# A change to a kernel

A Trainium2 kernel in raw Bass. Each change is traced through the code before it is run; then its result is given, and at the end why.

## The inputs

From the reference program:

~~~python
kernel_name = 'mk_adaln_d1_jaxref_r4_58890e'
_drawn_inputs = setup_inputs
def setup_inputs(seed: int=0):
    np.random.seed(seed)
    _w = jnp.asarray
    def _L0_attn_setup():
        import jax, jax.numpy as jnp
        import numpy as np
        B, T, EMB, HEADS = (4, 512, 256, 16)
        CHUNK = EMB // HEADS
        key = jax.random.key(seed)
        kx, kq, kk, kv, ku = jax.random.split(key, 5)
        s = CHUNK ** (-0.5)
        return {'x': jax.random.normal(kx, (B, T, EMB), jnp.float32), 'Wq': jax.random.normal(kq, (CHUNK, CHUNK), jnp.float32) * s, 'Wk': jax.random.normal(kk, (CHUNK, CHUNK), jnp.float32) * s, 'Wv': jax.random.normal(kv, (CHUNK, CHUNK), jnp.float32) * s, 'Wu': jax.random.normal(ku, (EMB, EMB), jnp.float32) * EMB ** (-0.5), 'bu': jnp.zeros((EMB,), jnp.float32)}
    _L0_attn_in = _L0_attn_setup()
    def _L0_ffn_setup():
        import jax, jax.numpy as jnp
        import numpy as np
        E = 16
        K = 4
        NG = 4
        TG = 2
        SCALE = 2.5
        NORM_TOPK = True
        H = 256
        I = 128
        SH_I = I * 2
        B, S = (2, 512)
        key = jax.random.key(seed)
        ks = jax.random.split(key, 9)
        def w(k, shape, fan_in):
            return jax.random.normal(k, shape, jnp.float32) * (1.0 / np.sqrt(fan_in))
        return {'hidden_states': jax.random.normal(ks[0], (B, S, H), jnp.float32), 'gate_w': w(ks[1], (E, H), H), 'gate_bias': jnp.zeros((E,), jnp.float32), 'Wg': w(ks[2], (E, I, H), H), 'Wu': w(ks[3], (E, I, H), H), 'Wd': w(ks[4], (E, H, I), I), 'Ws_g': w(ks[5], (SH_I, H), H), 'Ws_u': w(ks[6], (SH_I, H), H), 'Ws_d': w(ks[7], (H, SH_I), SH_I)}
    _L0_ffn_in = _L0_ffn_setup()
    _L0_c = _w((lambda *s: np.random.randn(*s).astype(np.float32) * 0.05)(1, 256))
    _L0_wmod = _w((lambda *s: np.random.randn(*s).astype(np.float32) * 0.05)(256, 6 * 256) * 256 ** (-0.5))
    _d = {'L0_attn_x': _L0_attn_in['x'], 'L0_attn_Wq': _L0_attn_in['Wq'], 'L0_attn_Wk': _L0_attn_in['Wk'], 'L0_attn_Wv': _L0_attn_in['Wv'], 'L0_attn_Wu': _L0_attn_in['Wu'], 'L0_attn_bu': _L0_attn_in['bu'], 'L0_ffn_gate_w': _L0_ffn_in['gate_w'], 'L0_ffn_gate_bias': _L0_ffn_in['gate_bias'], 'L0_ffn_Wg': _L0_ffn_in['Wg'], 'L0_ffn_Wu': _L0_ffn_in['Wu'], 'L0_ffn_Wd': _L0_ffn_in['Wd'], 'L0_ffn_Ws_g': _L0_ffn_in['Ws_g'], 'L0_ffn_Ws_u': _L0_ffn_in['Ws_u'], 'L0_ffn_Ws_d': _L0_ffn_in['Ws_d'], 'L0_c': _L0_c, 'L0_wmod': _L0_wmod}
    _x0 = _d['L0_attn_x']
    _d['L0_attn_x'] = jax.random.normal(jax.random.fold_in(jax.random.key(seed), 1), (1, 4096, 256), dtype=_x0.dtype)
    del _x0
    return _d
def setup_inputs(seed=0):
    import zlib
    import numpy as np
    out = dict(_drawn_inputs(seed))
    spreads = {'L0_attn_bu': (0.0, 0.1), 'L0_ffn_gate_bias': (0.0, 0.1)}
    factors = {}
    for name, (base, spread) in spreads.items():
        noise = np.random.default_rng([zlib.crc32(name.encode()), seed]).standard_normal(out[name].shape)
        drawn = base * np.exp(spread * noise) if base else spread * noise
        out[name] = jnp.asarray(drawn.astype(out[name].dtype))
    for name, factor in factors.items():
        out[name] = (out[name] * factor).astype(out[name].dtype)
    return out
~~~

## The kernel

This version passes the check below. Parts that the changes do not touch are left out, as marked.

~~~python
import itertools
from contextlib import ExitStack
import concourse.bass as bass
from concourse import mybir
F32 = mybir.dt.float32
F32R = mybir.dt.float32r
BF16 = mybir.dt.bfloat16
I32 = mybir.dt.int32
ALU = mybir.AluOpType
ACT = mybir.ActivationFunctionType
AX_X = mybir.AxisListType.X
P = 128
T = 4096
D = 256
H = 16
C = D // H
NS = D // P
NT = T // P
BW = 512
# ... lines 20 to 32 left out
NG = 4
TG = 2
RSCALE = 2.5
I = 128
SHARED = 2
U = SHARED + E
EARLY = 4
WU = 2 * NS * I + D
EPG = E // NG
XW = D + E + NG
NTILES = (T * TG + NG * (BW - 1)) // BW
FILLS = (NG * T + BW) // P
XR = 3
ROW_ORDER = list(range(NB - 1, -1, -1))
INSIDE = NB - 2
CHAINS = ((5 * TPB, 3 * TPB), (3 * TPB, 2 * TPB), (0, 3 * TPB))
CHAIN_OF = [2, 2, 2, 1, 1, 0, 0, 0]
CHAIN_BLOCKS = [[b for b in ROW_ORDER if CHAIN_OF[b] == g] for g in range(len(CHAINS))]
KEPT = ROW_ORDER[-XR:]
# ... lines 52 to 75 left out
def prepare(nc, t, d):
    with ExitStack() as ctx:
        def sb(name, shape, dt):
            return ctx.enter_context(nc.sbuf_tensor(name, shape, dt))
        def sem(name):
            return ctx.enter_context(nc.semaphore(name))
# ... lines 82 to 123 left out
        with nc.Block() as block:
            @block.sync
            def _(sp):
# ... lines 127 to 151 left out
            def _(pool):
# ... lines 153 to 157 left out
                def select(out, op, fill, base, pattern, channels):
                    link(pool.affine_select(out=out, in_=out, compare_op=op, fill=fill, base=base,
# ... lines 160 to 191 left out
            def _(dve):
# ... lines 193 to 247 left out
                def lows(c0):
                    for c in range(c0, c0 + 2):
                        if c >= TPB * 2:
                            for ins in itertools.islice(gate_steps, 2):
# ... lines 252 to 272 left out
            def _(act):
# ... lines 274 to 305 left out
            def _(pe):
# ... lines 307 to 360 left out
                              start=True, stop=True).then_inc(s_qk, 1)
                    if s == 0:
                        values(c)
                pe.wait_ge(s_mod, 2)
                pe.matmul(modp[:, :], ones1[:, :], grow[:, :], start=True, stop=True).then_inc(s_bc, 1)
PAIRS = HG // 2
QR = 6
NP = 4
ST_BANKS = 3
S_RING = 2
K0_AT = (5, 6, 7, 13, 14, 15)
K1_AT = (18, 30, 34, 46, 50, 54)
LATE = [(b, w, h) for b in range(1, NB) for w in range(2) for h in range(2)]
NX = len(LATE)
LATE_AT = [2 + 3 * i for i in range(NX)]
def key_order(j):
    wide, narrow = list(range(TPB * j + 1)), list(range(TPB * j + 1, TPB * (j + 1)))
    if j == 0:
        return wide + narrow
    return wide[:2] + [k for pair in zip(narrow, wide[2:]) for k in pair] + wide[2 + len(narrow):]
BLOCKS = [(G, j) for G in range(NG4) for j in (range(NB) if G % 2 == 0 else range(NB - 1, -1, -1))]
STEPS = [(G, j, k) for G, j in BLOCKS for k in key_order(j)]
FIRST = [i for i, step in enumerate(STEPS) if i == 0 or STEPS[i - 1][:2] != step[:2]]
LAST = [i - 1 for i in FIRST[1:]] + [len(STEPS) - 1]
NUMBER = {gj: n for n, gj in enumerate(BLOCKS)}
PIECES = ((0, BW), (BW, 4 * BW), (4 * BW, T))
def query_start(j, k):
    return max(0, k - TPB * j) * P
def halves(s):
    c0 = query_start(*STEPS[s][1:])
    return [(max(c0, h), h + BW // 2) for h in (0, BW // 2) if c0 < h + BW // 2]
# ... lines 392 to 397 stand in the diff
ON_POOL = (4, 5, 6, 7)
SPACE = 8064
def follow_up(now, b):
    at = now + SOON[b]
    work = [(at, "PT", b), (at + 1.0, "PP", b), (at + 2.0, "VA", (b, 0)), (at + 3.0, "VA", (b, 2)), (at + 3.1, "PW", b)]
    if b not in ON_POOL:
        work += [(at + 4.0, "ND", (b, 0)), (at + 5.0, "ND", (b, 1))]
# ... lines 405 to 414 stand in the diff
    g = CHAIN_OF[b]
    if b == CHAINS[g][0] // TPB and g < 2:
        apart = 1.0 if g == 0 else 0.5
        work += [(at + 11.0, "SG", g)] + [(at + 11.5 + apart * i, "RT", (g, 3)) for i in range(12)]
        if g == 0:
            at += 23.5
            work += [(at, "CN", g)] + [(at + 0.5 + i, "RT", (g, 3)) for i in range(5)]
            at += 5.5
            work += [(at, "RD", g)]
            work += [(at + 0.5 + 0.6 * i, "SC", divmod(i + TG * CHAINS[0][0], TG)) for i in range(TG * CHAINS[0][1])]
    return work
def attention_order():
    jobs = []
    for n, (G, j) in enumerate(BLOCKS):
        own = [(n, p, r, c, BW if c < j else (r + 1) * P) for r in range(TPB) for c in range(j + 1)
               for p in range(PAIRS)]
        jobs += [(x, i == 0, i == len(own) - 1) for i, x in enumerate(own)]
    upto = [sum(PAIRS * TPB * (j + 1) for G, j in BLOCKS[:n + 1]) for n in range(len(BLOCKS))]
    marks = [(FIRST[n] - 3.0, upto[n]) for n in range(len(BLOCKS)) if n <= NB or n >= 3 * NB]
    def target(now):
        for (s0, c0), (s1, c1) in zip(marks, marks[1:]):
            if now < s1:
                return c0 + (c1 - c0) * max(0.0, now - s0) / (s1 - s0)
        return marks[-1][1]
    pieces = [(s, h) for s in range(len(STEPS)) for h in range(len(halves(s)))]
    events, turned, closed, due = [], [], [], []
    ring, sent, asked, weighed = [0], [0], [0], [0]
    def fill(times):
        i = sum({"ST": 2, "X": 1}.get(kind, 0) for kind, e in events)
        events.append(("FILL", (i, times)))
# ... lines 445 to 448 left out
    def scores(now, most=len(jobs)):
        until = sent[0] + most
        while sent[0] < min(until, len(jobs)) and target(now) >= sent[0] + 1 - 1e-6:
            x, first, last = jobs[sent[0]]
# ... lines 453 to 456 left out
            events.append(("S", (ring[0], x, first)))
            ring[0] += 1
            sent[0] += 1
# ... lines 460 to 463 left out
        before = len(events)
# ... lines 465 to 477 left out
    def project(now):
        taken = False
        while due and due[0][0] <= now and not taken:
            if due[0][1] in ON_VECTOR and target(now) - sent[0] >= 1.5 and now < len(STEPS):
                break
            _, kind, e = due.pop(0)
# ... lines 484 to 488 left out
        return taken and target(now) - sent[0] < BEHIND
# ... lines 490 to 505 left out
    for s, (G, j, k) in enumerate(STEPS):
# ... lines 507 to 527 left out
        for u, at in enumerate(LATE_AT):
            if s == at:
                events.append(("X", u))
            if s == at + 1:
                events.append(("WP", u))
            if s == at + 2:
                events.append(("WS", u))
        for u, at in enumerate(cut_at, NX):
            if s == at - 3:
                events.append(("WL", u))
            if s == at:
                events.append(("WP", u))
            if s == at + 3:
# ... lines 541 to 545 left out
        most = closing(s + 0.5)
        if not project(s + 0.5):
            scores(s + 0.5, most)
# ... lines 549 to 552 left out
        most = closing(s + 1)
        if not project(s + 1):
            scores(s + 1, most)
# ... lines 556 to 560 left out
    assert sent[0] == len(jobs) and not turned and not closed
    return events
def attend(nc, t, d):
    with ExitStack() as ctx:
        def sb(name, shape, dt):
            return ctx.enter_context(nc.sbuf_tensor(name, shape, dt))
        def sem(name):
            return ctx.enter_context(nc.semaphore("at_" + name))
# ... lines 569 to 571 left out
        rt = t["routing"]
# ... lines 573 to 581 left out
        S = [ctx.enter_context(nc.psum_tensor(f"S{i}", [P, 2, BW], F32)) for i in range(S_RING)]
# ... lines 583 to 597 left out
        for kind, e in events:
# ... lines 599 to 605 left out
            def need(name, which, value):
                if value > reached.get(name, 0):
                    reached[name] = value
                    eng.wait_ge(which, value)
# ... lines 610 to 612 left out
        with nc.Block() as block:
            @block.sync
            def _(sp):
# ... lines 616 to 622 left out
                for kind, e in events:
# ... lines 624 to 626 left out
                    elif kind == "K":
                        G, i, _ = e
# ... lines 629 to 648 left out
                    elif kind == "XL":
                        if ROW_ORDER.index(e) >= XR:
                            need(f"xo{e + XR}", rt["s_xo"][e + XR], 16)
                        load_x(sp, t, d, e)
                    elif kind == "XS":
                        need("base", rt["s_base"], ROW_ORDER.index(e) + 1)
                        sp.dma_start(d["x1"][e], x_of(t, e).rearrange("p a n -> p (a n)")).then_inc(rt["s_xo"][e], 16)
# ... lines 656 to 683 left out
                for b in ROW_ORDER[:NB - XR]:
                    need(f"xo{b}", rt["s_xo"][b], 16)
            @block.gpsimd
            def _(pool):
                need = needs(pool)
                for kind, e in events:
                    if kind == "PAD":
                        need("wl", s_wl, 16 * NX)
                        pool.memset(pad[:, 0:D + E], 0.0).then_inc(s_pad, 1)
                        pool.iota(pad[:, D + E:D + E + TPB * NG], [[P, TPB], [0, NG]], base=2 * T,
# ... lines 694 to 713 left out
                    elif kind == "PB":
                        need("ws", s_ws, 32 * (NX + 3 * U))
                        base(pool, t, *e, wcut[:, :, :].bitcast(F32))
                    elif kind == "SC":
                        pool.wait_ge(rt["s_rows"], 1)
                        scatter_tile(pool, t, d, *e)
                    elif kind == "ST" and e[1] == 1:
                        s = e[0]
                        G, j, k = STEPS[s]
                        if k >= TPB * j:
# ... lines 724 to 726 left out
                            pool.affine_select(out=tri, in_=tri, compare_op=ALU.is_ge, fill=0.0, base=0,
                                               pattern=[[0, HG], [1, P]], channel_multiplier=-1).then_inc(s_tri, 1)
            @block.tensor
            def _(pe):
# ... lines 731 to 739 left out
                for kind, e in events:
                    if kind == "S":
# ... lines 742 to 751 left out
                        out = S[slot % S_RING]
# ... lines 753 to 778 left out
                    elif kind == "FILL":
                        i, times = e
                        read(need, i - ST_BANKS)
                        for _ in range(times):
# ... lines 783 to 807 left out
                    elif kind == "MT":
# ... lines 809 to 811 left out
                        pe.transpose(S[slot % S_RING][0:HG * TPB, 0, 0:P], nm[:, n % 2, :],
                                     t["identf"][:, :]).then_inc(s_full, 1)
                    elif kind in IN_RING:
                        slot, b = e
                        need("free", s_free, slot - S_RING + 1)
                        out = S[slot % S_RING]
# ... lines 818 to 820 left out
                        elif kind == "PP":
                            need("free", s_free, slot_of["PT", b] + 1)
                            need("wus", rt["s_wus"], NS)
                            ins = project_rows(pe, t, out, t["yT"])
                        elif kind == "PX":
                            need("xn", rt["s_xn"], ROW_ORDER.index(b) + 1)
                            ins = turn_rows(pe, t, t["xe"][:, TPB * b:TPB * b + TPB, :], out)
                        elif kind == "PL":
                            b, i = b
                            need("free", s_free, slot_of["PX", b] + 1)
                            ins = logits(pe, t, out, (i, i + 1))
                        else:
                            need("mask", rt["s_mask"], b + 1)
                            ins = count_places(pe, t, b, out[:, 0, :])
                        ins.then_inc(s_full, 1)
                    elif kind == "YO":
# ... lines 837 to 839 left out
                        for i in range(TPB):
                            ins = pe.transpose(S[slot % S_RING][:, 0, i * P:(i + 1) * P],
# ... lines 842 to 844 left out
            def _(act):
                need = needs(act)
                for kind, e in events:
# ... lines 848 to 866 left out
                    elif kind == "SG":
                        need("lg", rt["s_lg"], ROW_ORDER.index(CHAINS[e][0] // TPB) + 1)
                        score = chain_scores(t, e)
                        act.activation(score, score, ACT.Exp, scale=-1.0).then_inc(rt["s_sig"], 1)
            @block.vector
            def _(dve):
# ... lines 873 to 876 left out
                for kind, e in events:
                    if kind == "S":
# ... lines 879 to 883 left out
                        dve.tensor_reduce(mx[:, n % 2, a:a + step + 1:step, c], S[slot % S_RING][:, :, 0:w],
# ... lines 885 to 891 left out
                    elif kind == "MT":
# ... lines 893 to 896 left out
                        dve.tensor_copy(mrow[:, n % 2, :], S[slot_m % S_RING][0:HG * TPB, 0, 0:P]
                                        ).then_inc(s_free, 1)
                    elif kind == "YO":
# ... lines 900 to 904 left out
                        m = S[slot_y % S_RING][:, 0, :].rearrange("p (i a c) -> p i a c", i=TPB, c=32)
# ... lines 906 to 914 left out
                    elif kind == "PT":
                        need("full", s_full, e[0] + 1)
                        dve.tensor_copy(t["yT"][:, :, :], S[e[0] % S_RING][:, :, :]).then_inc(s_free, 1)
                    elif kind == "PP":
                        need("full", s_full, e[0] + 1)
                        residual(dve, t, e[1], S[e[0] % S_RING]).then_inc(s_free, 1)
# ... lines 921 to 925 left out
                    elif kind == "PX":
                        need("full", s_full, e[0] + 1)
                        dve.tensor_copy(t["hn"][:, :, :], S[e[0] % S_RING][:, :, :]).then_inc(s_free, 1)
                    elif kind == "PL":
                        slot_l, (b, i) = e
                        need("full", s_full, slot_l + 1)
                        dve.tensor_copy(rt["scores"][:, TPB * b + i:TPB * b + i + 2, :],
                                        S[slot_l % S_RING][:, 0, i * E:(i + 2) * E].rearrange("p (i n) -> p i n", n=E)
                                        ).then_inc(s_free, 1)
                        need("free", s_free, slot_l + 1)
                        if i:
                            dve.nop().then_inc(rt["s_lg"], 1)
                    elif kind == "RT":
                        g, times = e
                        if steps is None:
                            need("sig", rt["s_sig"], g + 1)
                            dve.wait_ge(rt["s_bias"], 16)
                            steps = choose(dve, t, g, True)
                        run_chain(dve, t, steps, times)
                        rt["open"] = [steps]
                    elif kind == "CN":
                        slot_c, g = e
                        run_chain(dve, t, steps, 99)
                        need("full", s_full, slot_c + 1)
                        dve.tensor_copy(rt["counted"][:, 0:2 * CHAINS[g][1] * NG],
                                        S[slot_c % S_RING][:, 0, 0:2 * CHAINS[g][1] * NG]).then_inc(s_free, 1)
                        need("free", s_free, slot_c + 1)
                        steps = place_rows(dve, t, g, rt["counted"])
                    elif kind == "RD":
                        run_chain(dve, t, steps, 99)
                        steps, rt["open"] = None, []
                        dve.nop().then_inc(rt["s_rows"], 1)
def row_space(whole, nc, buf):
    at = [0]
    def take(n, dt=F32):
        v = buf[:, at[0]:at[0] + n].bitcast(dt)
        at[0] += n
        return v
    def sem(name):
        return whole.enter_context(nc.semaphore(name))
# ... lines 966 to 968 left out
    yT, hn = (take(NS * BW).rearrange("p (s n) -> p s n", n=BW) for _ in range(2))
# ... lines 970 to 972 left out
    rows = take(NT * TG, I32).rearrange("p (n k) -> p n k", k=TG)
# ... lines 974 to 978 left out
    r["ve"], r["rstd"] = (take(2 * TPB).rearrange("p (a i) -> p a i", a=2) for _ in range(2))
    r["half"] = take(TPB)
    assert at[0] <= SPACE
    for name in ("s_wu", "s_gw", "s_bias", "s_wus", "s_xb", "s_ve", "s_rstd", "s_xn", "s_base", "s_lg", "s_sig",
                 "s_mask", "s_route", "s_rows", "s_const", "s_norm", "s_pool", "s_half"):
# ... lines 984 to 986 left out
    return dict(routing=r, yT=yT, hn=hn, wu=wu, token=token, rows=rows, tile_g=tile_g, tile_unit=tile_unit,
                tile_row=tile_row, tile_cw=tile_cw)
def routing_space(buf):
# ... lines 990 to 994 left out
    r, at = {}, 0
    for name, n in sizes:
        r[name] = buf[:, at:at + n]
        at += n
    assert at <= EPG * BW
# ... lines 1000 to 1010 left out
def place_in_order(b):
    return ROW_ORDER.index(b)
def x_of(t, b):
    return t["routing"]["x"][place_in_order(b) % XR]
# ... lines 1015 to 1026 left out
def load_unit(sp, t, d, u):
    sp.dma_start(t["units"][:, u, :, :].rearrange("p a n -> p (a n)").bitcast(F32),
                 d["parts"][u].rearrange("p a n -> p (a n)")).then_inc(t["s_w"][0 if u < SHARED else 1], 16)
# ... lines 1030 to 1032 left out
def route_constants(pool, t):
# ... lines 1034 to 1036 left out
    def numbers(out, pattern, base, channels):
        link(pool.iota(out, pattern, base=base, channel_multiplier=channels, allow_small_or_imprecise_dtypes=True))
# ... lines 1039 to 1044 left out
    link(pool.affine_select(out=r["earlier"], in_=r["earlier"], compare_op=ALU.is_gt, fill=0.0,
                            base=0, pattern=[[1, P]], channel_multiplier=-1))
# ... lines 1047 to 1050 left out
    link(pool.affine_select(out=r["upto4"], in_=r["upto4"], compare_op=ALU.is_ge, fill=0.0,
                            base=0, pattern=[[1, NG], [-1, NG]], channel_multiplier=0))
# ... lines 1053 to 1058 left out
def power(pool, t, b):
    r, o = t["routing"], place_in_order(b)
    pool.wait_ge(r["s_ve"], o + 1)
    pool.tensor_tensor(r["rstd"][:, o % 2, :], r["ve"][:, o % 2, :], r["half"], ALU.pow).then_inc(r["s_rstd"], 1)
def base(pool, t, b, i, room):
    r = t["routing"]
    pool.wait_ge(r["s_xn"], place_in_order(b) + 1)
    x = x_of(t, b)[:, i:i + 2, :]
    linked(pool, t, "s_pool", pool.tensor_tensor(room, rows_of(t, b)[:, i:i + 2, :],
                                                 t["gbB"][:, :].unsqueeze(1).broadcast_to([P, 2, D]), ALU.mult))
    linked(pool, t, "s_pool", pool.tensor_tensor(x, x, room, ALU.add))
    if i:
        pool.nop().then_inc(r["s_base"], 1)
def scatter_tile(pool, t, d, n, k):
    pool.indirect_dma_start(d["lists"], bass.IndirectOffsetOnAxis(ap=t["rows"][:, n, k:k + 1], axis=0),
                            t["xe"][:, n, :], None).then_inc(t["s_sent"], 16)
# ... lines 1075 to 1079 left out
def project_rows(pe, t, out, yT):
    for i in range(TPB):
        for s in range(NS):
            ins = pe.matmul(out[:, i // 2, i % 2 * D:(i % 2 + 1) * D], yT[:, s, i * P:(i + 1) * P],
                            t["wu"][:, s, :], start=(s == 0), stop=(s == NS - 1))
    return ins
def logits(pe, t, out, tiles):
    pe.wait_ge(t["routing"]["s_gw"], 16)
    for i in tiles:
        for s in range(NS):
            ins = pe.matmul(out[:, 0, i * E:(i + 1) * E], t["hn"][:, s, i * P:(i + 1) * P],
# ... lines 1091 to 1097 left out
def residual(dve, t, b, projected):
    dve.wait_ge(t["routing"]["s_xb"], place_in_order(b) + 1)
    x = x_of(t, b)
    return dve.tensor_tensor(x, x, projected[:, :, :].rearrange("p a (i n) -> p (a i) n", n=D), ALU.add)
def variance(dve, t, b, i):
    r, o = t["routing"], place_in_order(b) % 2
# ... lines 1104 to 1111 left out
def normalise(dve, t, b, shift):
    r, o = t["routing"], place_in_order(b)
# ... lines 1114 to 1126 left out
def normalise_step(pool, t, b, step):
    r, o = t["routing"], place_in_order(b)
# ... lines 1129 to 1141 left out
def chain_scores(t, g):
    t0, n = CHAINS[g]
    return t["routing"]["scores"][:, t0:t0 + n, :]
def run_chain(dve, t, steps, times):
    for ins in itertools.islice(steps, times):
        if ins is None:
            return
        linked(dve, t, "s_route", ins)
def choose(dve, t, g, from_exp):
    r = t["routing"]
    t0, n = CHAINS[g]
    score, mask = chain_scores(t, g), r["chosen"][:, t0:t0 + n, :]
# ... lines 1154 to 1177 left out
    dve.tensor_scalar(mask, grank, float(TG) - 0.5, None, ALU.is_lt).then_inc(r["s_mask"], 1)
    dve.wait_ge(r["s_mask"], g + 1)
    yield dve.tensor_tensor(g4, g4, mask.unsqueeze(3).broadcast_to([P, n, NG, E // NG]), ALU.mult)
    yield dve.tensor_scalar(gtmp, mask, -1.0, -MASKED, ALU.add, ALU.mult)
# ... lines 1182 to 1200 left out
def count_places(pe, t, g, out):
    r = t["routing"]
    t0, n = CHAINS[g]
    pe.wait_ge(r["s_const"], 1)
    mask = r["chosen"][:, t0:t0 + n, :].rearrange("p t e -> p (t e)")
    pe.matmul(out[:, 0:n * NG], r["earlier"], mask, start=True, stop=True)
    return pe.matmul(out[:, n * NG:2 * n * NG], r["every"], mask, start=False, stop=True, skip_group_check=True)
def place_rows(dve, t, g, counted):
    r = t["routing"]
    t0, n = CHAINS[g]
# ... lines 1211 to 1255 left out
def experts(nc, t, d):
    own = KEPT + ROW_ORDER[:-XR]
    jobs = [("S", b) for b in own] + [("R", r) for r in range(NTILES)]
    job_of = {job: q for q, job in enumerate(jobs)}
    items, ends = [], []
    for q, (kind, x) in enumerate(jobs):
        n = SHARED if kind == "S" else EPG
# ... lines 1263 to 1265 left out
    reloaded = [b for b in own if b not in KEPT]
    tail = KEPT[1:]
    weighed_at = {("R", q + 1): 1 for q in range(len(jobs) - 1) if jobs[q + 1][0] == "R"}
    rest = {1: [("L", tail[0])], 3: [("L", tail[1])], 5: [("N", 2)]}
    finished_at = {use: it for it, some in rest.items() for use in some}
    uses = [("T", 0), ("L", KEPT[0])]
    for it, (q, k, last) in enumerate(items):
# ... lines 1273 to 1278 left out
    written = {use: n + 1 + sum(x[0] == "T" for x in uses[:n + 1]) for n, use in enumerate(uses)}
    chain_steps = 12
    with ExitStack() as ctx:
        def sb(name, shape, dt):
            return ctx.enter_context(nc.sbuf_tensor(name, shape, dt))
        def sem(name):
            return ctx.enter_context(nc.semaphore("ex_" + name))
        xe, rt = t["xe"], t["routing"]
        W = t["units"]
        ctx.enter_context(nc.sbuf_tensor("units_room", [P, U, 2, WU], F32R, side="right"))
        xs = sb("xs", [P, TPB, XW], F32)
        xb = xs[:, :, 0:D]
        yo = sb("yo", [P, 2, TPB, D], F32)
        wup = sb("wup", [P, 2, 2, 2 * NS * I], F32R)
        wdn = sb("wdn", [P, 2, 2, D], F32R)
        late = sb("late", [P, SPACE - 2 * TPB * D - 4 * WU], F32)
        hhi = sb("hhi", [P, 2, NS, BW], F32R)
        hlo = sb("hlo", [P, 2, NS, BW], F32R)
        sg = sb("sg", [P, 2, BW], F32)
# ... lines 1298 to 1300 left out
        cwb = late[:, 0:z0].rearrange("p (k n) -> p k n", n=BW)
        zw = late[0:E, z0:z0 + BW]
        idt = late[:, z0 + BW + 3 * NT + 4 * (NTILES + 1):][:, 0:4 * TPB].bitcast(I32).rearrange("p (a i) -> p a i", i=TPB)
        tp = ctx.enter_context(nc.psum_tensor("tpe", [P, NS, BW], F32))
        pair = [ctx.enter_context(nc.psum_tensor(f"gate_up{i}", [P, 2, BW], F32)) for i in range(2)]
        hg, hu = ([pair[i][:, w, :] for i in range(2)] for w in range(2))
        ya = ctx.enter_context(nc.psum_tensor("ya", [P, TPB, D], F32))
        ya2 = ya[:, :, :].rearrange("p (a i) n -> p a (i n)", a=2)
        turned = [t["yT"], sg[:, :, :]]
        home = dict(zip(reloaded, (xb, x_of(t, tail[0]), x_of(t, tail[1]), x_of(t, tail[0]), x_of(t, tail[1]))))
        before = {b: reloaded[i - 2] for i, b in enumerate(reloaded) if i >= 3}
# ... lines 1312 to 1317 left out
        s_u, s_d, s_sg, s_pr, s_ahi, s_act = sem("up"), sem("down"), sem("silu"), sem("product"), sem("act_high"), sem("act_low")
        s_cu, s_z, s_idt = sem("weighted_up"), sem("results_taken"), sem("tokens_taken")
        s_wu, s_wd = sem("up_copied"), sem("down_copied")
        s_cn, s_cc, s_hn = sem("counted"), sem("counts_copied"), sem("rows_turned")
        s_yt, s_yc, s_pj, s_pd, s_table = sem("y_turned"), sem("y_copied"), sem("projected"), sem("added"), sem("table_ready")
        s_xn, s_base, s_rows = rt["s_xn"], rt["s_base"], rt["s_rows"]
        all_sent = 16 * TG * NT
        def sent_upto(g):
            return 16 * TG * sum(n for t0, n in CHAINS[:g + 1])
        def needs(eng):
            reached = {}
            def need(name, which, value):
                if value > reached.get(name, 0):
                    reached[name] = value
                    eng.wait_ge(which, value)
            return need
        with nc.Block() as block:
            @block.sync
            def _(sp):
                need = needs(sp)
                def load_base(i):
# ... lines 1339 to 1341 left out
                    elif b in before:
                        need("took", s_took, job_of[("S", before[b])] + 1)
                    else:
                        need(f"out{tail[i - 1]}", s_out[tail[i - 1]], 16)
                    sp.dma_start(home[b], d["x1"][b].rearrange("p (i c) -> p i c", c=D)).then_inc(s_xb[b], 16)
                def load_tile(r):
                    if r == 0:
                        need("took", s_took, job_of[("S", reloaded[0])] + 1)
                        need("sent", t["s_sent"], all_sent)
# ... lines 1351 to 1367 left out
                def store(b):
                    need("took", s_took, job_of[("S", b)] + 1)
                    rows = x_of(t, b) if b in KEPT else rows_of(t, b)
# ... lines 1371 to 1373 left out
                def load_units(n):
                    for u in itertools.islice(units, n):
# ... lines 1376 to 1379 left out
                for i, b in enumerate(KEPT):
# ... lines 1381 to 1397 left out
                for b in own:
                    need(f"out{b}", s_out[b], 16)
            @block.gpsimd
            def _(pool):
                need = needs(pool)
                def copy_up(m):
                    if m == 0:
                        need("w", t["s_w"][1], 16 * E)
                        need("xbase", s_base, NB)
                        need("out", s_out[own[0]], 16)
                        need("tp", s_tp, written[("L", tail[1])])
                        need("pj", s_pj, 2)
                    if m >= 2:
                        need("u", s_u, tile_items[m - 2] + 1)
                    unit = units[m // EPG]
                    for part in range(2):
                        pool.tensor_copy(wup[:, m % 2, part, :],
                                         W[:, SHARED + m % EPG:U - EPG + m % EPG + 1, part, :][
                                             :, bass.ds(unit, 1), 0:2 * NS * I].rearrange(
                                             "p a n -> p (a n)")).then_inc(s_wu, 1)
                def copy_down(m):
                    if m >= 2:
                        need("d", s_d, tile_items[m - 2] + 1)
                    unit = units[m // EPG]
                    for part in range(2):
                        pool.tensor_copy(wdn[:, m % 2, part, :],
                                         W[:, SHARED + m % EPG:U - EPG + m % EPG + 1, part, :][
                                             :, bass.ds(unit, 1), 2 * NS * I:WU].rearrange(
                                             "p a n -> p (a n)")).then_inc(s_wd, 1)
                def send(r, i):
                    need("sc", s_sc, 16 * TPB * r)
                    need("z", s_z, 2 * r + i // 2 + 1)
                    need("idt", s_idt, r + 1)
                    for b in own:
                        need(f"out{b}", s_out[b], 16)
# ... lines 1433 to 1457 stand in the diff
                    if m % EPG == 0:
                        r = m // EPG
                        units[r] = pool.value_load(t["tile_unit"][0:1, r:r + 1], min_val=0, max_val=E - EPG)
                last = EPG * NTILES - 1
                pick_unit(0)
                copy_up(0)
                for m in range(last + 1):
                    if m < last:
                        pick_unit(m + 1)
                        copy_up(m + 1)
                    copy_down(m)
                    r, k = divmod(m, EPG)
                    if r and k == EPG - 1:
                        for i in range(2):
                            send(r - 1, i)
                    if r >= 2 and k == 0:
                        for i in range(2, TPB):
                            send(r - 2, i)
                for i in range(2, TPB):
                    send(NTILES - 2, i)
                for i in range(TPB):
                    send(NTILES - 1, i)
            @block.tensor
            def _(pe):
                need = needs(pe)
                def turn(q):
                    kind, x = jobs[q]
                    if kind == "R":
                        need("xs", s_xs, 16 * (x + 1))
                    else:
                        need("xn", s_xn, place_in_order(x) + 1)
                    need("tpf", s_tpf, use_of[("T", q)])
                    for half in range(NS):
                        for i in range(TPB):
                            rows = xe[:, TPB * x + i, :] if kind == "S" else xs[:, i, :]
# ... lines 1493 to 1522 left out
                    ins.then_inc(s_u, 1)
                def down(it):
                    q, k, last = items[it]
                    need("act", s_act, it + 1)
                    before, x = jobs[q - 1]
                    if it == 0:
                        need("pd", s_pd, 2)
                    if k == 0 and q and before == "S":
                        need("took", s_took, q)
                    if jobs[q][0] == "R":
                        m = tile_items.index(it)
                        need("wd", s_wd, 2 * (m + 1))
                        parts = wdn[:, m % 2, 0, :], wdn[:, m % 2, 1, :]
                    else:
                        parts = W[:, k, 0, 2 * NS * I:WU], W[:, k, 1, 2 * NS * I:WU]
                    for i in range(TPB):
                        if k == 0 and q and before == "R" and i % 2 == 0:
                            need("z", s_z, 2 * x + i // 2 + 1)
                        for m, (w, a) in enumerate(((parts[0], ahi), (parts[0], alo), (parts[1], ahi))):
                            ins = pe.matmul(ya[:, i, :], a[:, it % 2, i * P:(i + 1) * P], w,
                                            start=(k == 0 and m == 0 and i % 2 == 0), stop=(last and m == 2),
                                            skip_group_check=True)
                    ins.then_inc(s_d, 1)
                def finish_row_block(use):
                    kind, x = use
                    need("tpf", s_tpf, use_of[use])
                    if kind == "L":
                        need("hn", s_hn, KEPT.index(x) + 1)
                        ins = logits(pe, t, tp, range(TPB))
                    else:
                        need("mask", rt["s_mask"], x + 1)
# ... lines 1554 to 1564 stand in the diff
                    project_rows(pe, t, out, turned[i]).then_inc(s_pj, 1)
                finish_row_block(("L", KEPT[0]))
                for it, (q, k, last) in enumerate(items):
                    up(it)
                    if it:
                        down(it - 1)
                    if k == 0 and q + 1 < len(jobs):
                        turn(q + 1)
                    for use in rest.get(it, []):
                        finish_row_block(use)
                    if weighed_at.get(("R", q + 1)) == k:
                        turn_weights(q + 1)
                down(len(items) - 1)
            @block.scalar
            def _(act):
                need = needs(act)
                def high(q):
                    if q >= 2:
                        need("u", s_u, ends[q - 2])
                    for half in range(NS):
                        need("tp", s_tp, written[("T", q)] - 1 + half)
                        act.activation(hhi[:, q % 2, half, :], tp[:, half, :], ACT.Copy).then_inc(s_hi, 1)
                def collect(q):
                    kind, x = jobs[q]
                    need("d", s_d, ends[q])
                    if x == 0:
                        need("took", s_took, len(own))
                        for b in tail:
                            need(f"out{b}", s_out[b], 16)
                    if x >= 2:
                        need("sc", s_sc, 16 * TPB * (x - 1))
                    for i in range(0, TPB, 2):
                        act.activation(yo[:, x % 2, i:i + 2, :], ya[:, i:i + 2, :], ACT.Copy).then_inc(s_z, 1)
                def weights(q):
                    need("tp", s_tp, written[("C", q)])
                    need("cws", s_cws, 16 * jobs[q][1])
                    if jobs[q][1] == 0:
                        need("pj", s_pj, 2)
                    act.activation(zw, tp[0:E, 0, :], ACT.Copy).then_inc(s_tpf, 1)
                def keep_turned(q):
                    if q:
                        need("tp", s_tp, written[("L", KEPT[q - 1])])
                    need("tp", s_tp, written[("T", q)])
                    act.activation(t["hn"], tp[:, :, :], ACT.Copy).then_inc(s_hn, 1)
                def finish_row_block(use):
                    kind, x = use
                    if kind == "L":
                        need("tp", s_tp, written[use])
                        act.activation(rt["scores"][:, TPB * x:TPB * x + TPB, :], tp[:, 0, 0:TPB * E].rearrange(
                            "p (i n) -> p i n", n=E), ACT.Copy).then_inc(s_tpf, 1)
                        if x == tail[1]:
                            need("tpf", s_tpf, use_of[use] + 1)
                            score = chain_scores(t, 2)
                            act.activation(score, score, ACT.Sigmoid).then_inc(rt["s_sig"], 1)
                high(0)
                for i, out in enumerate((ya2, pair[1][:, :, :])):
                    need("yt", s_yt, i + 1)
                    act.activation(turned[i], out, ACT.Copy).then_inc(s_yc, 1)
                keep_turned(0)
                finish_row_block(("L", KEPT[0]))
                for it, (q, k, last) in enumerate(items):
                    need("u", s_u, it + 1)
                    need("act", s_act, it - 1)
                    if it < 2:
                        need("pj", s_pj, 2)
                    act.activation(sg[:, it % 2, :], hg[it % 2], ACT.Silu).then_inc(s_sg, 1)
                    if it >= 2:
                        need("d", s_d, it - 1)
                    need("pr", s_pr, it + 1)
                    act.activation(ahi[:, it % 2, :], sg[:, it % 2, :], ACT.Copy).then_inc(s_ahi, 1)
                    if k == 0:
                        if q and jobs[q - 1][0] == "R":
                            collect(q - 1)
                        if q < len(jobs) - 1:
                            high(q + 1)
                        if q + 1 < len(KEPT):
                            keep_turned(q + 1)
# ... lines 1642 to 1647 left out
            def _(dve):
                need = needs(dve)
                def low(q):
                    if q >= 2:
                        need("u", s_u, ends[q - 2])
                    if q < len(KEPT):
                        need("hn", s_hn, q + 1)
# ... lines 1655 to 1664 left out
                def take(q):
                    b = jobs[q][1]
                    need("d", s_d, ends[q])
                    if b in KEPT:
                        need("base", s_base, place_in_order(b) + 1)
                        ins = dve.tensor_tensor(x_of(t, b), x_of(t, b), ya[:, :, :], ALU.add)
                    else:
                        need(f"xb{b}", s_xb[b], 16)
                        need("sent", t["s_sent"], sent_upto(CHAIN_OF[b]))
# ... lines 1674 to 1678 left out
                def placed(g, which, count, counts):
                    need(which, count, written.get(("N", g), 1))
                    n = 2 * CHAINS[g][1] * NG
                    yield dve.tensor_copy(rt["counted"][:, 0:n], counts[:, 0:n])
                    dve.nop().then_inc(s_cc if g == 1 else s_tpf, 1)
                    yield from place_rows(dve, t, g, rt["counted"])
                    dve.nop().then_inc(s_rows, 1)
                def second_chain():
                    need("sig", rt["s_sig"], 2)
                    for steps in rt["open"] or [choose(dve, t, 1, True)]:
                        yield from steps
                def last_chain():
                    yield from at_least(finished_at[("L", tail[1])])
                    need("sig", rt["s_sig"], 3)
                    yield from choose(dve, t, 2, False)
                    yield from at_least(finished_at[("N", 2)])
                    yield from placed(2, "tp", s_tp, tp[:, 0, :])
                    yield from tile_table(dve, t)
                    dve.nop().then_inc(s_table, 1)
                chain, now = last_chain(), [-1]
                run_chain(dve, t, second_chain(), 99)
                run_chain(dve, t, placed(1, "cn", s_cn, pair[0][:, 0, :]), 99)
                low(0)
                for i, (b, out) in enumerate(zip(tail, (pair[0], ya2))):
                    need("pj", s_pj, i + 1)
                    residual(dve, t, b, out).then_inc(s_pd, 1)
                    need("pd", s_pd, i + 1)
                    for n in (0, 2):
                        variance(dve, t, b, n)
                for shift in range(2):
                    normalise(dve, t, tail[0], shift)
                for it, (q, k, last) in enumerate(items):
                    kind, x = jobs[q]
                    now[0] = it
                    need("u", s_u, it + 1)
                    up = hu[it % 2]
                    if kind == "R":
                        need(f"cwb{k}", s_cwb[k], 16 * (x + 1))
                        m = tile_items.index(it)
                        dve.tensor_tensor(up, up, cwb[:, k, :], ALU.mult).then_inc(s_cu, 1)
# ... lines 1719 to 1724 stand in the diff
                    dve.tensor_tensor(alo[:, it % 2, :], sg[:, it % 2, :], ahi[:, it % 2, :].bitcast(F32),
                                      ALU.subtract).then_inc(s_act, 1)
                    if k == 0:
                        if q and jobs[q - 1][0] == "S":
                            take(q - 1)
                        if q < len(jobs) - 1:
                            low(q + 1)
                            if jobs[q + 1][0] == "R":
                                tokens(jobs[q + 1][1])
                    if it == 0:
# ... lines 1735 to 1741 stand in the diff
            return c.enter_context(nc.sbuf_tensor(name, shape, dt))
        t = {}
        t["identf"] = sb(ctx, "identf", [P, P], F32)
        t["mod"] = sb(ctx, "mod", [P, 4], F32)
        t["gbB"] = sb(ctx, "gbB", [P, D], F32)
        t["s_sent"] = ctx.enter_context(nc.semaphore("rows_sent"))
        t["s_w"] = [ctx.enter_context(nc.semaphore(f"weights_in{i}")) for i in range(2)]
        with nc.sbuf_tensor("units", [P, U, 2, WU], F32R, side="right") as units:
            t["units"] = units
        big = sb(ctx, "big", [P, NT * XW], F32)
        t["h2"] = big[:, 0:NT * D].rearrange("p (b s n) -> p b s n", s=NS, n=BW)
        t["beyond"] = big[:, NT * D:NT * XW]
        t["y"] = big[:, 0:NT * D].rearrange("p (i n) -> p i n", n=D)
        t["xe"] = big[:, :].rearrange("p (i n) -> p i n", n=XW)
        with ExitStack() as mid:
            t["gab"] = sb(mid, "gab", [P, 2 * D], F32)
            t["modB"] = sb(mid, "modB", [P, 2, D], F32)
            with ExitStack() as early:
                with ExitStack() as later:
                    sb(later, "below", [P, TPB * XW - 4 * D], F32)
                    space = sb(later, "row_space", [P, SPACE], F32)
                    t.update(row_space(ctx, nc, space))
                t["K"] = [sb(early, "K0", [P, HG // 2, T], F32R)]
                t["idh"] = sb(early, "idh", [P, 2, P], BF16)
                t["maskh"] = sb(early, "maskh", [P, 2, P], BF16)
                t["wbd"] = sb(early, "wbd", [P, 3, P], F32)
                t["Q"] = sb(early, "Q", [P, QR, HG // 2, BW], F32R)
                t["V"] = sb(early, "V", [P, NG4, NT, HG * VC], F32)
                t["ones"] = sb(early, "ones", [1, BW], F32)
                t["s_piece"] = [early.enter_context(nc.semaphore(f"k0_in{i}")) for i in range(3)]
# ... lines 1772 to 1810 left out
~~~

## The check

Each version is built for the chip and then run in the instruction-level simulator with its race detector on. The run must end, and the outputs must be finite and agree with the reference within bounds. A version can fail by a data race, a semaphore race, a deadlock, NaN or inf, wrong values, a read of memory that it has not written, or a refusal by the build. The simulator fills memory that was never written with NaN and refuses most reads of bytes that still belong to an earlier tile. The race detector takes semaphore waits and drains, with what follows from them, as order. Queue order serves between TensorE's matmuls and transposes, except in the row-tile case below; on another engine it does not order a compute instruction's write after an earlier compute instruction's read, whatever the distance. It also counts as data races, when nothing orders them, two engines on one PSUM bank and 32-partition quadrant, reads included; two matmuls from different row tiles of one tiling mode into one bank and quadrant; and two Pool instructions in which different Q7 cores both read or both write the same 16 partitions, the cores being counted from each operand's start partition. A wait on an engine's compute instruction covers its earlier compute instructions. Most reads of SBUF or PSUM bytes last written under another tensor's name are refused, padding included.

## Change 1, to the kernel above

~~~diff
--- before.py
+++ after.py
@@ -392,6 +392,7 @@
 PIECES_BEFORE = [sum(len(halves(i)) for i in range(s)) for s in range(len(STEPS) + 1)]
 DIAGONALS_BEFORE = [sum(k >= TPB * j for G, j, k in STEPS[:s]) for s in range(len(STEPS) + 1)]
 BEHIND = 1
+BETWEEN = 3
 IN_RING = ("PT", "PP", "PX", "PL", "CN")
 ON_VECTOR = ("PT", "PP", "VA", "ND", "PX", "RT")
 SOON = [0, 0, 0.5, 4, 4, 5, 6, 6]
@@ -405,10 +406,8 @@
         at -= 2.5
     else:
         work += [(at + 4.0 + 1.2 * i, "NP", (b, i)) for i in range(3)]
-    late = 99.0 if b in KEPT else 0.0
-    work += [(at + 8.0 + late, "PB", (b, 0)), (at + 9.2 + late, "PB", (b, 2))]
     if b not in KEPT:
-        work += [(at + 8.5, "PX", b), (at + 9.5, "PL", (b, 0)), (at + 10.5, "PL", (b, 2)),
+        work += [(at + 8.0, "PB", (b, 0)), (at + 9.2, "PB", (b, 2)), (at + 8.5, "PX", b), (at + 9.5, "PL", (b, 0)), (at + 10.5, "PL", (b, 2)),
                  (at + 12.0, "XS", b), (at + 14.0, "XL", b - XR)]
         if b > XR:
             work += [(at + 16.0, "XB", b - XR)]
@@ -1433,25 +1432,30 @@
                     pool.indirect_dma_start(d["out_rows"], bass.IndirectOffsetOnAxis(ap=idt[:, r % 4, i:i + 1], axis=0),
                                             yo[:, r % 2, i, :], None, bounds_check=T - 1, oob_is_err=False,
                                             compute_op=ALU.add).then_inc(s_sc, 16)
+                sent = [TG * CHAINS[0][1]]
+                def scatters(some, most):
+                    need("sent", t["s_sent"], 16 * sent[0])
+                    for n, k in itertools.islice(some, most):
+                        scatter_tile(pool, t, d, n, k)
+                        sent[0] += 1
                 biased(pool, t, tail[1])
                 need("rows", s_rows, 2)
-                need("sent", t["s_sent"], sent_upto(0))
                 second = itertools.product(range(CHAINS[1][0], sum(CHAINS[1])), range(TG))
+                third = itertools.product(range(CHAINS[2][0], sum(CHAINS[2])), range(TG))
+                scatters(second, 6)
                 for b in tail:
-                    for n, k in itertools.islice(second, 3):
-                        scatter_tile(pool, t, d, n, k)
                     power(pool, t, b)
-                need("pj", s_pj, 1)
-                for b, i in itertools.product(tail, (0, 2)):
-                    base(pool, t, b, i, t["yT"][:, 0, :].rearrange("p (i n) -> p i n", n=D))
-                need("sg", s_sg, finished_at[("L", tail[1])] + 2)
-                for n, k in second:
-                    scatter_tile(pool, t, d, n, k)
+                for i in (0, 2):
+                    base(pool, t, KEPT[0], i, yo[:, 0, 0:2, :])
+                scatters(second, 8)
+                for i in (0, 2):
+                    base(pool, t, tail[0], i, yo[:, 0, 0:2, :])
+                scatters(second, 8)
+                for i in (0, 2):
+                    base(pool, t, tail[1], i, yo[:, 0, 0:2, :])
                 need("rows", s_rows, 3)
-                need("sent", t["s_sent"], sent_upto(1))
-                for n in range(CHAINS[2][0], sum(CHAINS[2])):
-                    for k in range(TG):
-                        scatter_tile(pool, t, d, n, k)
+                for _ in range(3):
+                    scatters(third, 8)
                 need("table", s_table, 1)
                 units = {}
                 def pick_unit(m):
@@ -1554,11 +1558,11 @@
                         ins = count_places(pe, t, x, tp[:, 0, :])
                     ins.then_inc(s_tp, 1)
                 need("w", t["s_w"][0], 16 * SHARED)
+                need("mask", rt["s_mask"], 2)
+                count_places(pe, t, 1, pair[0][:, 0, :]).then_inc(s_cn, 1)
                 turn(0)
                 for out, b in zip((ya2, pair[1]), tail):
                     turn_rows(pe, t, t["y"][:, TPB * b:TPB * b + TPB, :], out).then_inc(s_yt, 1)
-                need("mask", rt["s_mask"], 2)
-                count_places(pe, t, 1, pair[0][:, 0, :]).then_inc(s_cn, 1)
                 need("cc", s_cc, 1)
                 for i, out in enumerate((pair[0], ya2)):
                     need("yc", s_yc, i + 1)
@@ -1719,6 +1723,8 @@
                         need("cu", s_cu, m + 1)
                     need("sg", s_sg, it + 1)
                     dve.tensor_tensor(sg[:, it % 2, :], sg[:, it % 2, :], up, ALU.mult).then_inc(s_pr, 1)
+                    if kind == "S":
+                        run_chain(dve, t, chain, BETWEEN)
                     need("ahi", s_ahi, it + 1)
                     if it >= 2:
                         need("d", s_d, it - 1)
@@ -1735,7 +1741,7 @@
                         for shift in range(2):
                             normalise(dve, t, tail[1], shift)
                     if kind == "S":
-                        run_chain(dve, t, chain, 99 if it == len(own) * SHARED - 1 else chain_steps)
+                        run_chain(dve, t, chain, 99 if it == len(own) * SHARED - 1 else chain_steps - BETWEEN)
 def build(nc, d):
     with ExitStack() as ctx:
         def sb(c, name, shape, dt):
~~~

### Trace

1. The diff, hunk by hunk.
 - `BETWEEN = 3` is a new constant.
 - `follow_up`: blocks in KEPT lose their "PB" events, which came with `late = 99.0` added. Other blocks keep theirs.
 - Pool in experts: a `scatters` helper waits on `s_sent` per group. `base` is now called for KEPT[0] too. The scratch `room` moves from `t["yT"][:, 0, :]` to `yo[:, 0, 0:2, :]`. The waits `pj >= 1` and `sg` go, and the `sent_upto` waits become running ones.
 - PE: `count_places` into `pair[0]` moves ahead of `turn(0)` and the tail transposes.
 - DVE: `run_chain(..., BETWEEN)` goes between the product and the `ahi` wait for "S" items, and the later call takes `chain_steps - BETWEEN`, 12 - 3 = 9 steps.

2. Blocks. ROW_ORDER is 7..0, so KEPT = [2, 1, 0], tail = [1, 0], and `place_in_order` gives 5, 6, 7. With XR = 3, `x_of` uses slot 2 for block 2, slot 0 for block 1 and slot 1 for block 0.

3. Does `s_base` still count correctly with block 2's base moved? Attention gives blocks 7 to 3, five increments. The experts then do 2, 1, 0, reaching 6, 7, 8. `take` asks for place + 1, so 6, 7, 8, and `copy_up` asks for NB = 8. The count holds.

4. Scatter counts. `sent` starts at TG*12 = 24, and 16*24 = `sent_upto(0)`. The second chain has 8 tiles * 2 = 16 scatters, taken as 6, 8, 2. The third has 24, taken as 3*8. The waits are 384, 480, 608, 640, 768, 896, each equal to everything issued so far. Nothing waits for a scatter not yet issued, and the last total is all_sent at 1024.

5. Is there a deadlock from the moved `count_places`? It waits for `s_mask >= 2`, which DVE already reaches in attention, in `choose` for chain 1, behind `s_sig` 2. DVE then waits for `s_cn`, and PE raises it without waiting for anything after `turn(0)`. The next write to `pair[0]` is the projection, behind `need("cc", s_cc, 1)`, and `pair[1]` is another bank. ACT's `high(0)` only starts later. This closes.

6. DVE's extra chain steps sit before `need("ahi", ...)`. The chain waits only for things listed through `at_least(finished_at...)` and for `s_sig`/`s_tp`; the helper's body is left out. ACT's `ahi` needs only `pr`, incremented before the added call. No cycle shows.

7. The new scratch: where is `yo`? Before the `early` buffers, `mid` holds `gab` and `modB` (4*D floats), then "below" takes TPB*XW - 4*D, then "row_space" takes SPACE. In experts `xs` takes TPB*XW floats, then `yo`, `wup`, `wdn`, `late`. If `mid` is closed by then (that line is left out), `yo` begins exactly at row_space's first float. The sizes agree: `late` is SPACE - 2*TPB*D - 4*WU, which makes it end where row_space ends. `yo` is therefore row_space floats 0 to 2047, `wup` 2048 to 4095, `wdn` 4096 to 5119, and `late` starts at 5120.

8. What does row_space keep there? The takes before `yT, hn` are left out, but the printed waits fix them.
 - `collect(0)` writes only `yo` and first waits for `took >= len(own)` and for `out{b}` of both tail blocks. `store` reads `x_of(t, b)` for a KEPT block.
 - `copy_up(0)` writes `wup` and waits for `out` of own[0] = 2, for `pj` 2 (readers of yT) and for the logits of tail[1] (readers of hn).
 These fit x slots 0, 1, 2 at 0, 1024, 2048, yT at 3072 and hn at 4096. `yo` covers slots 0 and 1, the x rows of tail blocks 1 and 0. `yo[:, 0, 0:2, :]` is then floats 0 to 511, the first two tiles of `x_of(t, 1)`.

9. Is x of block 1 dead when Pool first uses the room? Pool issues six scatters, then `power` for 1 and 0, each waiting on `s_ve` (7, then 8). That places Pool after DVE's `residual` and `variance` of both tails. `base(pool, t, KEPT[0], 0, yo...)` then waits only for `s_xn >= 6`, already true from attention. It writes the product into floats 0 to 511.
 Block 1 still needs its x. DVE next runs `normalise(dve, t, tail[0], shift)`, which must take x and the rstd; its body is left out. `base` of block 1 later adds into x, `take` adds `ya` to it, and `store` sends it out.

10. Does anything order DVE's normalise of block 1 against Pool's write? DVE's normalise follows `s_rstd`, raised by `power`. Pool's write comes after that and waits for nothing from DVE beyond `s_ve` 8, which the variances raise before normalise begins. `s_xn >= 6` is not normalise of block 1, which would be 7. So the write can fall before, during or after the read. The old code had the tail blocks' scratch in yT, released by `pj >= 1`, and touched no live x.

11. Is there a second consequence on Pool itself? At `base(pool, t, tail[0], 0, yo[:, 0, 0:2, :])`, room and x are the same floats. The product overwrites x, then `x + room` reads as x bytes last written under the name `yo`. That read would be refused, or would yield wrong sums. It is met later: it waits for `s_xn >= 7` and follows eight more scatters and their `s_sent` wait.

12. Does the later owner of `yo` clash as well? `collect(0)` waits for `took >= len(own)`. `take` of block 0 waits for `s_base >= 8`, which follows every use of the room. ACT against Pool is ordered.

13. Operands: `yo` is F32 SBUF with shape [P, 2, D], legal for Pool and of the shape of the rows. Of the memories, the Trainium skill's page on GPSIMD bars only PSUM, so the build has no visible objection to the new room.

14. Weighing. The scatter counts, `s_base` and the moved matmul close. The new scratch lies over the live x rows of block 1. The first clash in time is Pool's write of `room` for block 2 against DVE's normalise of block 1, with no semaphore between them: a data race. If the race is not reported first, the next candidate is the refused read of x bytes owned by `yo`, then wrong values. The placement of x is inferred from waits and sizes, which leaves a little doubt.

Verdict before the run: it fails with a data race (chance of passing: 6 in 100).

### Result

The version failed with a data race.

~~~text
RaceCondition: Single-core race (core 0)
WRITE(yo) without proper synchronization with prior op READ(row_space) which is DVE instruction #1694, but this WRITE is only synchronized with DVE instructions through #1693.
Prior Instruction I-31337 : DVE TensorScalarPtr wait:S[rows_s_rstd]>=7 out=[dt.float32@big_set+1104:[[8832, 128], [1, 256]]] in=[dt.float32@row_space_set:[[8064, 128], [1, 256]], dt.float32@row_space_set+7952:[[8064, 128], [1, 1]], dt.float32@modB_set+256:[[512, 128], [1, 256]]] op0=AluOpType.subtract reverse0=False op1=AluOpType.mult reverse1=False apply_transpose=False is_tensor_scalar_addr=False is_scalar_tensor_tensor=True is_tensor_tensor_scan=False negate_second_output=False 
Current Instruction I-24594 :  PL TensorTensor wait:S[rows_s_xn]>=6 out=[dt.float32@yo_set:[[2048, 128], [1, 512]]] in=[dt.float32@big_set+2208:[[8832, 128], [276, 2], [1, 256]], dt.float32@gbB_set:[[256, 128], [0, 2], [1, 256]]] op=AluOpType.mult  update:S[rows_s_pool]++1
~~~

## Trying a fix

Steps 8 to 10 found this fault. The message's read is DVE instruction #1694 at `row_space_set` +0, with `rows_s_rstd` >= 7 and output in `big_set`: `normalise` of block 1. The write is Pool's 512-float product at `yo_set` +0, behind `rows_s_xn` >= 6, ordered only through #1693. Step 11's overlap needs the same new room.

~~~diff
--- before.py
+++ after.py
@@ -1446,12 +1446,14 @@
                 for b in tail:
                     power(pool, t, b)
+                need("pj", s_pj, 1)
+                room = t["yT"][:, 0, :].rearrange("p (i n) -> p i n", n=D)
                 for i in (0, 2):
-                    base(pool, t, KEPT[0], i, yo[:, 0, 0:2, :])
+                    base(pool, t, KEPT[0], i, room)
                 scatters(second, 8)
                 for i in (0, 2):
-                    base(pool, t, tail[0], i, yo[:, 0, 0:2, :])
+                    base(pool, t, tail[0], i, room)
                 scatters(second, 8)
                 for i in (0, 2):
-                    base(pool, t, tail[1], i, yo[:, 0, 0:2, :])
+                    base(pool, t, tail[1], i, room)
                 need("rows", s_rows, 3)
                 for _ in range(3):
~~~

The room returns to `yT`, whose reader, the first projection, ends at `pj` 1. Pool's `power` of block 0 already waits for `s_ve` 8, which follows `pj` 2, so the wait adds no cycle. All three bases stay between the scatter groups, and `copy_up(1)` overwrites `yT` only after them on Pool. The remaining risk is a hidden fault in the split chain steps, whose `at_least` body is left out, or in left-out users of `yT`. Chance of passing: 84 in 100.

The patched version passed the check.

The run confirms that moving the scratch to `yT` removes the race, and that no hidden fault showed in the split chain steps or in left-out users of `yT`, two risks the forecast left open; the patched version was not run on a chip. The patch cures the fault. It gives up the scratch in `yo` and the dropped `pj` wait, which adds no order: `power` of block 0 already covers it. That `copy_up(1)` overwrites `yT` is inferred from sizes and waits, since the layout is left out.

## Why change 1 failed

Memory that a compute instruction reuses under another name needs a semaphore or drain that covers the old data's last reader; an earlier instruction on that reader's engine is not enough. The stated check and the message give the rule. Before the change the tail blocks' scratch lay in `yT`, dead once the first projection was done.

On a chip the values would be wrong too. The Trainium skill's overview calls unsynchronised access to one memory a real hazard. By the code, even a late write destroys block 1's first two x tiles before its own `base` (not run).

The trace in hindsight. Two claims of step 6 were false, without effect on the verdict. It lists all that the chain waits for, but the printed `choose` also has `dve.wait_ge(r["s_mask"], g + 1)`; DVE raises that count itself just before, so it makes no cycle. Step 6 also says that ACT's `ahi` needs only `pr`, but for `it >= 2` ACT also has `need("d", s_d, it - 1)`. That wait is for `down(it - 2)`, which needs `s_act >= it - 1`, raised by DVE two items earlier, so the printed lines still show no cycle.

Steps 9 and 10 decided it. The message settles that `yo` starts on block 1's x, the part of the placement in steps 7 and 8 that the verdict needed; it had rested on left-out takes and an unseen close of `mid`. Step 6 rested on the unseen `at_least`; the patched version keeps the split chain steps and the moved `count_places`, and it passed. The counts of step 4 hold.

The second fault, step 11's `room` aliasing block 1's own x in `base`, was not run to. The patched version does not have it, since its room is in `yT`.

To carry over. When a scratch operand moves to a tensor that reuses another's SBUF, list what still lives at those bytes. Check that some wait or drain covers the last reader of that data, not merely an earlier instruction on the reader's engine.
